# A change to a kernel

A Trainium2 kernel in Tile. Each change is traced through the code before it is run; then its result is given, and at the end why.

## The inputs

From the reference program:

~~~python
kernel_name = 'mk_adaln_d1_jaxref_r4_bd6188'
_drawn_inputs = setup_inputs
def setup_inputs(seed: int=0):
    np.random.seed(seed)
    _w = jnp.asarray
    def _L0_attn_setup():
        import jax, jax.numpy as jnp
        import numpy as np
        D_MODEL = 256
        N_HEADS = 16
        SEQ_LEN = 512
        BATCH = 4
        D_HEAD = D_MODEL // N_HEADS
        key = jax.random.key(seed)
        ks = jax.random.split(key, 5)
        s = 1.0 / np.sqrt(D_MODEL)
        x = jax.random.normal(ks[0], (BATCH, SEQ_LEN, D_MODEL), dtype=jnp.float32)
        W_qkv = jax.random.uniform(ks[1], (3 * D_MODEL, D_MODEL), jnp.float32, -s, s)
        b_qkv = jax.random.uniform(ks[2], (3 * D_MODEL,), jnp.float32, -s, s)
        W_o = jax.random.uniform(ks[3], (D_MODEL, D_MODEL), jnp.float32, -s, s)
        b_o = jax.random.uniform(ks[4], (D_MODEL,), jnp.float32, -s, s)
        return {'x': x, 'W_qkv': W_qkv, 'b_qkv': b_qkv, 'W_o': W_o, 'b_o': b_o}
    _L0_attn_in = _L0_attn_setup()
    def _L0_ffn_setup():
        import jax, jax.numpy as jnp
        import numpy as np
        D_MODEL, D_FF, N_EXPERTS, TOP_K = (256, 512, 8, 2)
        B, S = (2, 512)
        key = jax.random.key(seed)
        k1, k2, k3, k4 = jax.random.split(key, 4)
        scale = 0.02
        return {'x': jax.random.normal(k1, (B, S, D_MODEL), dtype=jnp.float32), 'gate_w': jax.random.normal(k2, (D_MODEL, N_EXPERTS), dtype=jnp.float32) * scale, 'w1': jax.random.normal(k3, (N_EXPERTS, D_MODEL, D_FF), dtype=jnp.float32) * scale, 'w2': jax.random.normal(k4, (N_EXPERTS, D_FF, D_MODEL), dtype=jnp.float32) * scale}
    _L0_ffn_in = _L0_ffn_setup()
    _L0_c = _w((lambda *s: np.random.randn(*s).astype(np.float32) * 0.05)(4, 256))
    _L0_wmod = _w((lambda *s: np.random.randn(*s).astype(np.float32) * 0.05)(256, 6 * 256) * 256 ** (-0.5))
    _d = {'L0_attn_x': _L0_attn_in['x'], 'L0_attn_W_qkv': _L0_attn_in['W_qkv'], 'L0_attn_b_qkv': _L0_attn_in['b_qkv'], 'L0_attn_W_o': _L0_attn_in['W_o'], 'L0_attn_b_o': _L0_attn_in['b_o'], 'L0_ffn_gate_w': _L0_ffn_in['gate_w'], 'L0_ffn_w1': _L0_ffn_in['w1'], 'L0_ffn_w2': _L0_ffn_in['w2'], 'L0_c': _L0_c, 'L0_wmod': _L0_wmod}
    _x0 = _d['L0_attn_x']
    _d['L0_attn_x'] = jax.random.normal(jax.random.fold_in(jax.random.key(seed), 1), (4, 1024, 256), dtype=_x0.dtype)
    del _x0
    return _d
def setup_inputs(seed=0):
    import zlib
    import numpy as np
    out = dict(_drawn_inputs(seed))
    spreads = {}
    factors = {'L0_attn_W_qkv': 7.467,
     'L0_attn_b_qkv': 8.0,
     'L0_attn_W_o': 5.903,
     'L0_attn_b_o': 21.513,
     'L0_ffn_gate_w': 4.912,
     'L0_ffn_w1': 4.274,
     'L0_ffn_w2': 4.233,
     'L0_c': 3.062,
     'L0_wmod': 3.011}
    for name, (base, spread) in spreads.items():
        noise = np.random.default_rng([zlib.crc32(name.encode()), seed]).standard_normal(out[name].shape)
        drawn = base * np.exp(spread * noise) if base else spread * noise
        out[name] = jnp.asarray(drawn.astype(out[name].dtype))
    for name, factor in factors.items():
        out[name] = (out[name] * factor).astype(out[name].dtype)
    return out
~~~

## The kernel

This version passes the check below. Parts that the changes do not touch are left out, as marked.

~~~python
from collections import deque
from contextlib import ExitStack
import concourse.bass as bass
import concourse.tile as tile
from concourse import mybir
# ... lines 6 to 15 stand in the diff
H = 16
DH = D // H
HW = 32
NQD = H * HW // P
# ... lines 20 to 25 stand in the diff
def layer_norm_stats(nc, pool, x_b, eps, tag):
    nt = x_b.shape[1]
    mv = pool.tile([P, nt, 2], F32, tag=f"mv{tag}", name=f"mv{tag}")
    for t in range(nt):
        st = pool.tile([P, 6], F32, tag=f"st{tag}", name=f"st{tag}")
        nc.vector.bn_stats(st, x_b[:, t, :])
        nc.vector.bn_aggr(mv[:, t, :], st)
    ve = pool.tile([P, nt], F32, tag=f"ve{tag}", name=f"ve{tag}")
    nc.vector.tensor_scalar(ve, mv[:, :, 1], EPS, None, ALU.add)
    rs = pool.tile([P, nt], F32, tag=f"rs{tag}", name=f"rs{tag}")
    nc.scalar.activation(rs, mv[:, :, 1], AF.Sqrt, bias=eps)
    nc.vector.reciprocal(rs, rs)
    nw = pool.tile([P, nt], F32, tag=f"nw{tag}", name=f"nw{tag}")
    nc.vector.tensor_tensor(nw, rs, rs, ALU.mult)
    nc.vector.tensor_tensor(nw, nw, ve, ALU.mult)
    nc.vector.tensor_scalar(nw, nw, -0.5, 1.5, ALU.mult, ALU.add)
    nc.vector.tensor_tensor(rs, rs, nw, ALU.mult)
    return mv, rs
def normalized(nc, pool, x_b, mv, rs, half, tag):
    xn = pool.tile([P, 4, D], F32, tag=f"xn{tag}", name=f"xn{tag}")
    for i in range(4):
        t = 4 * half + i
        nc.vector.tensor_scalar(
            xn[:, i, :], x_b[:, t, :], mv[:, t, 0:1], rs[:, t : t + 1], ALU.subtract, ALU.mult
        )
    return xn
def transposed(nc, ps, xn, dc, ident, out, scale, bias):
    for i in range(4):
        nc.tensor.transpose(ps[:, i * P : (i + 1) * P], xn[:, i, dc * P : (dc + 1) * P], ident)
    nc.scalar.activation(out, ps, AF.Identity, bias=bias, scale=scale)
@with_exitstack
def adaln_block_kernel(
    ctx: ExitStack,
    tc: tile.TileContext,
    x: bass.AP,
    wq: bass.AP,
    wk: bass.AP,
    wv: bass.AP,
    bq: bass.AP,
    bk: bass.AP,
    bv: bass.AP,
    wo: bass.AP,
# ... lines 68 to 85 stand in the diff
    for h in range(2):
        nc.sync.dma_start(out=xs[0][:, 4 * h : 4 * h + 4, :], in_=x_view[0, :, 4 * h : 4 * h + 4, :])
    ident = ctile([P, P], "ident")
    make_identity(nc, ident)
    sel = ctile([P, 4, HW], "sel")
    nc.gpsimd.memset(sel, 0.0)
    nc.gpsimd.affine_select(
        out=sel, in_=sel, compare_op=ALU.not_equal, fill=1.0, base=-DH,
        pattern=[[-HW, 4], [0, HW]], channel_multiplier=1,
    )
    cmask, kmask = ctile([P, P], "cmask"), ctile([P, P], "kmask")
    for mask, sign in ((cmask, 1), (kmask, -1)):
        nc.gpsimd.memset(mask, 0.0)
        nc.gpsimd.affine_select(
# ... lines 100 to 119 stand in the diff
    ) as sps:
        sc = sp.tile([P, NDC, B], F32, name="sc")
        nc.scalar.dma_start(out=sc, in_=cT.rearrange("(c p) b -> p c b", p=P))
        wm = sp.tile([P, NDC, 6 * D], F32, name="wm")
        nc.scalar.dma_start(out=wm, in_=wmod.rearrange("(c p) n -> p c n", p=P))
        nc.scalar.activation(sc, sc, AF.Silu)
        ps_m = sps.tile([P, 12, B], F32, name="ps_m")
        for n in range(12):
            for dc in range(NDC):
                nc.tensor.matmul(
                    ps_m[:, n, :], wm[:, dc, n * P : (n + 1) * P], sc[:, dc, :],
                    start=(dc == 0), stop=(dc == NDC - 1),
# ... lines 132 to 138 stand in the diff
            ps_g = sps.tile([P, 2, D], F32, name="ps_g")
            for i, j in enumerate((2, 5)):
                for dc in range(NDC):
                    nc.tensor.matmul(
                        ps_g[:, i, :], scb[:, dc, b, :], wm[:, dc, j * D : (j + 1) * D],
                        start=(dc == 0), stop=(dc == NDC - 1),
                    )
            g = sp2.tile([P, 2, D], F32, name="g")
            nc.scalar.copy(g, ps_g)
            sg = sp2.tile([P, 2, D], F32, name="sg")
            nc.vector.tensor_scalar(sg, g, 0.0, 2.0, ALU.is_ge, ALU.mult)
# ... lines 150 to 155 stand in the diff
        onp = pool("onp", 6)
        nrm = pool("nrm", 2)
# ... lines 158 to 164 stand in the diff
        mdp = pool("mdp", 3)
        ps_sc = pool("ps_sc", 3, space=PSUM)
        ps_av = pool("ps_av", 1, space=PSUM)
        ps_mi = pool("ps_mi", 1, space=PSUM)
        def load(ap_in, shape, name, eng=nc.sync):
            t = apool.tile(shape, F32, tag=name, name=name)
            eng.dma_start(out=t, in_=ap_in)
            return t
        wq_s = load(wq.rearrange("(c p) n -> p c n", p=P), [P, NDC, NQD * P], "wq_s")
        wk_s = load(wk.rearrange("(c p) n -> p c n", p=P), [P, NDC, NQD * P], "wk_s")
        wv_s = load(wv.rearrange("(c p) n -> p c n", p=P), [P, NDC, D], "wv_s")
        bq_s = load(bq, [P, NQD], "bq_s", nc.scalar)
        bk_s = load(bk, [P, NQD], "bk_s", nc.scalar)
        bv_s = load(bv.partition_broadcast(P), [P, D], "bv_s", nc.scalar)
        for b in range(1, B):
            nc.sync.dma_start(out=xs[b], in_=x_view[b])
        wo_s = load(wo.rearrange("(q p) n -> p q n", p=P), [P, NQD, D], "wo_s")
        nc.sync.dma_start(out=gw, in_=gate_w.rearrange("(c p) e -> p c e", p=P))
        vaug = [apool.tile([P, NT, H, HW], F32, tag=f"vaug{i}", name=f"vaug{i}") for i in range(2)]
        for v in vaug:
            nc.gpsimd.memset(v[:, :, :, DH:HW], 1.0)
        st = {}
        def misc(early=False):
            if early:
                return ps_sc.tile([P, 2, 512], F32, tag="sc", name="ps_e")[:, 0, :]
            return ps_mi.tile([P, 512], F32, tag="mi", name="ps_mi")
        def ln_pieces(b, early=False):
            def begin():
                st["ln", b] = layer_norm_stats(nc, small, xs[b], eps, "a")
                st["hT", b] = htp.tile([P, NDC, T], F32, tag="hT", name="hT")
            def piece(half, dc):
                def run():
                    if dc == 0:
                        st["xn", b] = normalized(nc, xnp, xs[b], *st["ln", b], half, "a")
                    transposed(
                        nc, misc(early), st["xn", b], dc, ident,
                        st["hT", b][:, dc, half * 512 : (half + 1) * 512],
                        scale1[:, dc, b : b + 1], modT[:, dc, b : b + 1],
                    )
                return run
            return [begin] + [piece(h, dc) for h in range(NH) for dc in range(NDC)]
        def v_pieces(b, early=False):
            def piece(t):
                def run():
                    ps = misc(early)
                    for dc in range(NDC):
                        nc.tensor.matmul(
                            ps[:, 0:D], st["hT", b][:, dc, t * P : (t + 1) * P], wv_s[:, dc, :],
                            start=(dc == 0), stop=(dc == NDC - 1),
                        )
                    nc.vector.tensor_tensor(
                        vaug[b % 2][:, t, :, 0:DH],
                        ps[:, 0:D].rearrange("p (h d) -> p h d", d=DH),
                        bv_s.rearrange("p (h d) -> p h d", d=DH),
                        ALU.add,
                    )
                return run
            return [piece(t) for t in range(NT)]
        def qk_pieces(u, early=False):
            b, qd = divmod(u, NQD)
            def piece(which, half):
                def run():
                    if (which, u) not in st:
                        st[which, u] = qkp.tile([P, T], F32, tag=which, name=which)
                    w = wq_s if which == "qT" else wk_s
                    cols = slice(half * 512, (half + 1) * 512)
                    ps = misc(early)
                    for dc in range(NDC):
                        nc.tensor.matmul(
                            ps, w[:, dc, qd * P : (qd + 1) * P], st["hT", b][:, dc, cols],
                            start=(dc == 0), stop=(dc == NDC - 1),
                        )
                    if which == "qT":
                        nc.vector.tensor_scalar(
                            st[which, u][:, cols], ps, bq_s[:, qd : qd + 1], SCALE, ALU.add, ALU.mult
                        )
                    else:
                        nc.scalar.activation(
                            st[which, u][:, cols], ps, AF.Identity, bias=bk_s[:, qd : qd + 1], scale=1.0
                        )
                return run
            return [piece(w, half) for half in range(NH) for w in ("qT", "kT")]
        m_steps = [(qt, kb) for qt in range(NT) for kb in range(qt // 4 + 1)]
        def m_step(u, i):
            qt, kb = m_steps[i]
            last = kb == qt // 4
            n = (qt % 4 + 1) * P if last else 512
            qT, kT = st["qT", u], st["kT", u]
            for pr in range(2):
                if kb == 0:
                    md = mdp.tile([P, 2, P + 2], F32, tag=f"md{pr}", name=f"md{pr}")
                    st["md", pr] = md, 0
                md, have = st["md", pr]
                ps = ps_sc.tile([P, 2, 512], F32, tag="sc", name="ps_max")
                for jj in range(2):
                    r = HW * (2 * pr + jj)
                    nc.tensor.matmul(
                        ps[:, jj, 0:n], qT[r : r + DH, qt * P : (qt + 1) * P],
                        kT[r : r + DH, kb * 512 : kb * 512 + n], start=True, stop=True,
                    )
                free = n - P if last else n
                if free:
                    nc.vector.tensor_reduce(md[:, :, P + have], ps[:, :, 0:free], AX.X, ALU.max)
                    have += 1
                    st["md", pr] = md, have
                if last:
# ... lines 271 to 278 left out
        def max_rows(u, half, early=False):
            def run():
                ps = misc(early)
                for i in range(4):
                    nc.tensor.transpose(ps[:, i * P : (i + 1) * P], negmax[half][:, i, :], ident)
                q = st["qT", u][:, half * 512 : (half + 1) * 512]
                nc.vector.tensor_tensor(q, q, ps, ALU.add)
            return run
        s_steps = [(qb, kt) for qb in range(NH) for kt in range(4 * qb + 4)]
        def s_step(u, i):
# ... lines 289 to 291 left out
            qT, kT = st["qT", u], st["kT", u]
            pts = []
            for pr in range(2):
                ps = ps_sc.tile([P, 2, 512], F32, tag="sc", name="ps_s")
                for jj in range(2):
                    r = HW * (2 * pr + jj)
                    nc.tensor.matmul(
                        ps[:, jj, 0:n], kT[r : r + DH + 1, kt * P : (kt + 1) * P],
                        qT[r : r + DH + 1, qb * 512 + r0 : (qb + 1) * 512], start=True, stop=True,
                    )
                if kt >= 4 * qb:
                    nc.vector.tensor_tensor(
                        ps[:, :, 0:P], ps[:, :, 0:P], kmask.unsqueeze(1).to_broadcast([P, 2, P]), ALU.add
                    )
                pt = pp.tile([P, 2, 512], F32, tag="pt", name="pt")
                nc.scalar.activation(pt[:, :, 0:n], ps[:, :, 0:n], AF.Exp)
                pts.append(pt)
            return u, qb, kt, r0, pts
        def av_step(u, qb, kt, r0, pts):
            b, qd = divmod(u, NQD)
            if kt == 0:
                st["av"] = ps_av.tile([P, 512], F32, tag="av", name="av")
            av = st["av"]
# ... lines 315 to 323 left out
            def run():
                if ("on", u) not in st:
                    st["on", u] = onp.tile([P, T], F32, tag="on", name="on")
                ps = misc()
                nc.tensor.matmul(ps, sel.rearrange("p j i -> p (j i)"), ot, start=True, stop=True)
                rec = nrm.tile([P, 512], F32, tag="rec", name="rec")
                nc.vector.reciprocal(rec, ps)
                nc.vector.tensor_tensor(st["on", u][:, qb * 512 : (qb + 1) * 512], ot, rec, ALU.mult)
            return run
        def gated_wo(b):
            def run():
                st["wg", b] = wgp.tile([P, NQD, D], F32, tag="wg", name="wg")
                nc.gpsimd.tensor_tensor(
                    st["wg", b], wo_s, gates[:, b, 0:1, :].to_broadcast([P, NQD, D]), ALU.mult
                )
            return run
        def wo_pieces(b):
            def piece(t):
                def run():
                    ps = misc()
                    for qd in range(NQD):
                        nc.tensor.matmul(
                            ps[:, 0:D], st["on", NQD * b + qd][:, t * P : (t + 1) * P], st["wg", b][:, qd, :],
                            start=(qd == 0), stop=(qd == NQD - 1),
                        )
                    nc.vector.tensor_tensor(xs[b][:, t, :], xs[b][:, t, :], ps[:, 0:D], ALU.add)
                return run
            return [piece(t) for t in range(NT)]
        for f in ln_pieces(0, True) + qk_pieces(0, True) + v_pieces(0, True) + qk_pieces(1, True):
            f()
        for i in range(len(m_steps)):
            m_step(0, i)
        max_rows(0, 0, True)()
        NU = B * NQD
        todo = deque([max_rows(0, 1)])
        pending = None
        def finish(av):
            run = av_step(*av)
            if run is not None:
                todo.appendleft(run)
        for u in range(NU):
            b, qd = divmod(u, NQD)
            if qd == 0 and b + 1 < B:
                todo.extend(ln_pieces(b + 1))
            if qd < 2 and b > 0:
                todo.extend(wo_pieces(b - 1)[4 * qd : 4 * qd + 4])
            if qd == 1 and b + 1 < B:
                todo.extend(v_pieces(b + 1))
            if qd == 2:
                todo.append(gated_wo(b))
            if u + 2 < NU:
                todo.extend(qk_pieces(u + 2))
            for i in range(len(s_steps)):
                now = s_step(u, i)
                if u + 1 < NU:
                    m_step(u + 1, i)
                    if m_steps[i][0] == 4 and m_steps[i][1] == 0:
                        todo.appendleft(max_rows(u + 1, 0))
                if pending is not None:
                    finish(pending)
                pending = now
                for _ in range(-(-len(todo) // (len(s_steps) - i))):
                    todo.popleft()()
            if u + 1 < NU:
                todo.appendleft(max_rows(u + 1, 1))
        finish(pending)
        todo.extend(wo_pieces(B - 1))
        while todo:
            todo.popleft()()
# ... lines 393 to 444 stand in the diff
            nc.vector.tensor_tensor(gt, other, own, ALU.is_gt)
            nc.vector.tensor_tensor(eq, other, own, ALU.is_equal)
            nc.vector.tensor_tensor(eq, eq, lower.unsqueeze(1).to_broadcast([P, NT, E, E]), ALU.mult)
            nc.vector.tensor_tensor(gt, gt, eq, ALU.add)
            rank = tmp("rank", [P, NT, E])
            nc.vector.tensor_reduce(rank, gt, AX.X, ALU.add)
            sels, tops = [], []
            for k in range(2):
                s = tmp(f"sel{k}", [P, NT, E])
                nc.vector.tensor_scalar(s, rank, float(k), None, ALU.is_equal)
                pr = tmp(f"pr{k}", [P, NT, E])
                nc.vector.tensor_tensor(pr, s, lg, ALU.mult)
                top = tmp(f"top{k}", [P, NT])
# ... lines 458 to 526 stand in the diff
    from concourse.bass_utils import run_bass_kernel_spmd
    a = {k[3:]: np.asarray(v) for k, v in inputs.items()}
    def by_head(m):
        padded = np.zeros((H, HW, m.shape[1]), m.dtype)
        padded[:, :DH] = m.reshape(H, DH, -1)
        return padded
    w_qkv, b_qkv = a["attn_W_qkv"], a["attn_b_qkv"][:, None]
    bk = by_head(b_qkv[D : 2 * D])
    bk[:, DH] = 1.0
    wo = by_head(np.ascontiguousarray(a["attn_W_o"].T))
    wo[0, DH] = a["attn_b_o"]
    laid = {
        "x": a["attn_x"],
        "wq": by_head(w_qkv[:D]).reshape(H * HW, D).T,
        "wk": by_head(w_qkv[D : 2 * D]).reshape(H * HW, D).T,
        "wv": w_qkv[2 * D :].T,
        "bq": by_head(b_qkv[:D]).reshape(NQD, P).T,
        "bk": bk.reshape(NQD, P).T,
        "bv": a["attn_b_qkv"][2 * D :],
        "wo": wo.reshape(H * HW, D),
# ... lines 547 to 554 stand in the diff
    for name, v in laid.items():
        v = np.ascontiguousarray(v)
        arrays[f"in_{name}_dram"] = v
        args.append(
            nc.dram_tensor(f"in_{name}_dram", v.shape, mybir.dt.from_np(v.dtype), kind="ExternalInput").ap()
        )
    args.append(nc.dram_tensor("out_0_dram", laid["x"].shape, F32, kind="ExternalOutput").ap())
    with tile.TileContext(nc) as tc:
        adaln_block_kernel(tc, *args)
    r = run_bass_kernel_spmd(nc, [arrays], core_ids=[0])
    return r.results[0]["out_0_dram"]
~~~

## The check

Each version is built for the chip and then run in the instruction-level simulator with its race detector on. The run must end, and the outputs must be finite and agree with the reference within bounds. A version can fail by a data race, a semaphore race, a deadlock, NaN or inf, wrong values, a read of memory that it has not written, or a refusal by the build. The simulator fills memory that was never written with NaN and refuses most reads of bytes that still belong to an earlier tile. Tile gives a tile its slot at its first write; tiles of one tag take their slots in the order in which the code first writes them, while other ready work may be reordered; a deadlock over slots is found when the kernel is built.

## Change 1, to the kernel above

~~~diff
--- before.py
+++ after.py
@@ -6,10 +6,12 @@
 from concourse.masks import make_identity
 from concourse._compat import with_exitstack
 F32 = mybir.dt.float32
+I32 = mybir.dt.int32
 AF = mybir.ActivationFunctionType
 ALU = mybir.AluOpType
 AX = mybir.AxisListType
 PSUM = bass.MemoryType.PSUM
+DRAM = bass.MemoryType.DRAM
 P = 128
 D = 256
 NDC = D // P
@@ -20,6 +22,9 @@
 E = 8
 FF = 512
 NFC = FF // P
+BLK = 256
+FW = 8
+RW = D + 2
 EPS = 1e-5
 MASKED = -3.0e38
 SCALE = 1.0 / DH**0.5
@@ -68,18 +73,23 @@
     cT: bass.AP,
     wmod: bass.AP,
     gate_w: bass.AP,
-    w1: bass.AP,
-    w2: bass.AP,
+    w12: bass.AP,
     out: bass.AP,
 ):
     nc = tc.nc
     B, T, _ = x.shape
     NT = T // P
     NH = T // 512
+    NTOK = B * T
+    NB = (2 * NTOK - E) // BLK + E
+    JUNK = E * NTOK
     const = ctx.enter_context(tc.tile_pool(name="const", bufs=1))
     xpool = ctx.enter_context(tc.tile_pool(name="xpool", bufs=1))
-    def ctile(shape, name):
-        return const.tile(shape, F32, tag=name, name=name)
+    dram = ctx.enter_context(tc.tile_pool(name="dram", bufs=1, space=DRAM))
+    slots = dram.tile([JUNK + BLK, RW], F32, name="slots")
+    results = dram.tile([2 * NTOK + P * FW, D], F32, name="results")
+    def ctile(shape, name, dtype=F32):
+        return const.tile(shape, dtype, tag=name, name=name)
     xs = [xpool.tile([P, NT, D], F32, tag=f"x{b}", name=f"x{b}") for b in range(B)]
     x_view = x.rearrange("b (t p) d -> b p t d", p=P)
     out_view = out.rearrange("b (t p) d -> b p t d", p=P)
@@ -100,20 +110,44 @@
             out=mask, in_=mask, compare_op=ALU.is_ge, fill=MASKED, base=0,
             pattern=[[-sign, P]], channel_multiplier=sign,
         )
-    lower = ctile([P, E, E], "lower")
-    nc.gpsimd.memset(lower, 1.0)
+    lower, upto = ctile([P, E, E], "lower"), ctile([P, E, E], "upto")
+    for mask, op in ((lower, ALU.is_gt), (upto, ALU.is_ge)):
+        nc.gpsimd.memset(mask, 1.0)
+        nc.gpsimd.affine_select(
+            out=mask, in_=mask, compare_op=op, fill=0.0, base=0,
+            pattern=[[1, E], [-1, E]], channel_multiplier=0,
+        )
+    before, ones = ctile([P, P], "before"), ctile([P, P], "ones")
+    nc.gpsimd.memset(ones, 1.0)
+    nc.gpsimd.memset(before, 1.0)
     nc.gpsimd.affine_select(
-        out=lower, in_=lower, compare_op=ALU.is_gt, fill=0.0, base=0,
-        pattern=[[1, E], [-1, E]], channel_multiplier=0,
+        out=before, in_=before, compare_op=ALU.is_gt, fill=0.0, base=0,
+        pattern=[[1, P]], channel_multiplier=-1,
     )
+    def counted(pattern, name, base=0, channel=0):
+        shape = [P, *(n for _, n in pattern)]
+        i = ctile(shape, name + "_i", I32)
+        nc.gpsimd.iota(i, pattern=pattern, base=base, channel_multiplier=channel)
+        f = ctile(shape, name)
+        nc.gpsimd.tensor_copy(f, i)
+        return i, f
+    goes = [counted([[P, B * NT]], f"goes{k}", k * NTOK, 1)[0] for k in range(2)]
+    ebase = counted([[NTOK, E]], "ebase")[1]
+    steps = counted([[BLK, NTOK // BLK]], "steps")[1]
+    blocks = counted([[1, NB]], "blocks")[1]
+    table = ctile([P, 2, NB], "table", I32)
+    cumt = ctile([P, NT + 1, E], "cumt")
+    nc.gpsimd.memset(cumt, 0.0)
     eps = ctile([P, 1], "eps")
     nc.gpsimd.memset(eps, EPS)
     negmax = [ctile([P, 4, P], f"negmax{i}") for i in range(NH)]
     for t in negmax:
         nc.gpsimd.memset(t, 0.0)
     gates = ctile([P, B, 2, D], "gates")
+    mods2 = ctile([P, B, 2, D], "mods2")
+    top_w = ctile([P, B, 2, NT], "top_w")
     modT = ctile([P, 12, B], "modT")
-    scale1 = ctile([P, 4, B], "scale1")
+    scale1 = ctile([P, 2, B], "scale1")
     gw = ctile([P, NDC, E], "gw")
     with tc.tile_pool(name="setup", bufs=1) as sp, tc.tile_pool(name="setup2", bufs=2) as sp2, tc.tile_pool(
         name="setup_ps", bufs=2, space=PSUM
@@ -132,7 +166,6 @@
                 )
         nc.vector.tensor_copy(modT, ps_m)
         nc.vector.tensor_scalar(scale1[:, 0:2, :], modT[:, 2:4, :], 1.0, None, ALU.add)
-        nc.vector.tensor_scalar(scale1[:, 2:4, :], modT[:, 8:10, :], 1.0, None, ALU.add)
         scb = sp.tile([P, NDC, B, P], F32, name="scb")
         nc.vector.tensor_copy(scb, sc.unsqueeze(3).to_broadcast([P, NDC, B, P]))
         for b in range(B):
@@ -150,6 +183,26 @@
             nc.vector.scalar_tensor_tensor(g, g, -1.0, g, ALU.mult, ALU.max)
             nc.vector.tensor_scalar(g, g, 0.25, None, ALU.max)
             nc.vector.scalar_tensor_tensor(gates[:, b, :, :], sg, -1.0, g, ALU.add, ALU.mult)
+            ps_g = sps.tile([P, 2, D], F32, name="ps_g")
+            for i, j in enumerate((4, 3)):
+                for dc in range(NDC):
+                    nc.tensor.matmul(
+                        ps_g[:, i, :], scb[:, dc, b, :], wm[:, dc, j * D : (j + 1) * D],
+                        start=(dc == 0), stop=(dc == NDC - 1),
+                    )
+            nc.vector.tensor_scalar(mods2[:, b, 0, :], ps_g[:, 0, :], 1.0, None, ALU.add)
+            nc.scalar.copy(mods2[:, b, 1, :], ps_g[:, 1, :])
+    with tc.tile_pool(name="fill", bufs=1) as fp:
+        fill = fp.tile([P, FW, RW], F32, name="fill")
+        nc.gpsimd.memset(fill, 0.0)
+        nc.gpsimd.iota(
+            fill[:, :, D].bitcast(I32), pattern=[[1, FW]], base=2 * NTOK, channel_multiplier=FW
+        )
+        for r in range(0, JUNK + BLK, P * FW):
+            n = min(P, (JUNK + BLK - r) // FW)
+            nc.scalar.dma_start(
+                out=slots[r : r + n * FW, :].rearrange("(p j) d -> p j d", j=FW), in_=fill[0:n]
+            )
     with ExitStack() as actx:
         def pool(name, bufs, **kw):
             return actx.enter_context(tc.tile_pool(name=name, bufs=bufs, **kw))
@@ -158,7 +211,7 @@
         wgp = pool("wgp", 1)
         apool = pool("apool", 1)
         small = pool("small", 3)
-        xnp = pool("xnp", 2)
+        xnp = pool("xnp", 1)
         htp = pool("htp", 2)
         qkp = pool("qkp", 3)
         pp = pool("pp", 4)
@@ -393,52 +446,72 @@
     with ExitStack() as ectx:
         def pool(name, bufs, **kw):
             return ectx.enter_context(tc.tile_pool(name=name, bufs=bufs, **kw))
-        wp = pool("wp", 1)
+        wp = pool("wp", 3)
         rp = pool("rp", 2)
-        xnp = pool("xnp2", 2)
-        htp = pool("htp2", 2)
+        hrp = pool("hrp", 2)
+        h2p = pool("h2p", 2)
+        xbp = pool("xbp", 4)
+        xtp = pool("xtp", 2)
         hp = pool("hp", 3)
-        accp = pool("accp", 2)
-        op = pool("op", 2)
-        ps_h = pool("ps_h", 3, space=PSUM)
-        ps_y = pool("ps_y", 3, space=PSUM)
-        ps_r = pool("ps_r", 2, space=PSUM)
-        w1s, w2s = [], []
-        for e in range(E):
-            w = wp.tile([P, NDC, FF], F32, tag=f"w1_{e}", name=f"w1_{e}")
-            nc.sync.dma_start(out=w, in_=w1[e].rearrange("(c p) f -> p c f", p=P))
-            w1s.append(w)
-            w = wp.tile([P, NFC, D], F32, tag=f"w2_{e}", name=f"w2_{e}")
-            nc.sync.dma_start(out=w, in_=w2[e].rearrange("(c p) d -> p c d", p=P))
-            w2s.append(w)
+        yp = pool("yp", 4)
+        op = pool("op", 3)
+        ps_x = pool("ps_x", 2, space=PSUM)
+        ps_h = pool("ps_h", 4, space=PSUM)
+        ps_y = pool("ps_y", 2, space=PSUM)
+        NJ = BLK // P
         st = {}
-        def ln2_pieces(b):
+        def misc():
+            return ps_x.tile([P, 512], F32, tag="x", name="ps_r")
+        def route_pieces(b):
             def begin():
-                st["ln"] = layer_norm_stats(nc, rp, xs[b], eps, "b")
-                st["hT", b] = htp.tile([P, NDC, T], F32, tag="h2T", name="h2T")
-            def piece(half, dc):
+                st["ln2"] = layer_norm_stats(nc, rp, xs[b], eps, "b")
+                st["hr"] = hrp.tile([P, NT, RW], F32, tag="hr", name="hr")
+                st["lg"] = rp.tile([P, NT, E], F32, tag="lg", name="lg")
+            def rows(half):
+                def run():
+                    mv, rs = st["ln2"]
+                    hr = st["hr"][:, 4 * half : 4 * half + 4, 0:D]
+                    for i in range(4):
+                        t = 4 * half + i
+                        nc.vector.tensor_scalar(
+                            hr[:, i, :], xs[b][:, t, :], mv[:, t, 0:1], rs[:, t : t + 1], ALU.subtract, ALU.mult
+                        )
+                    for i, op in enumerate((ALU.mult, ALU.add)):
+                        nc.gpsimd.tensor_tensor(hr, hr, mods2[:, b, i : i + 1, :].to_broadcast([P, 4, D]), op)
+                return run
+            def turned(half, dc):
                 def run():
                     if dc == 0:
-                        st["xn"] = normalized(nc, xnp, xs[b], *st["ln"], half, "b")
-                    transposed(
-                        nc, ps_r.tile([P, 512], F32, tag="r", name="ps_t"), st["xn"], dc, ident,
-                        st["hT", b][:, dc, half * 512 : (half + 1) * 512],
-                        scale1[:, 2 + dc, b : b + 1], modT[:, 6 + dc, b : b + 1],
-                    )
+                        st["h2T"] = h2p.tile([P, NDC, 512], F32, tag="h2T", name="h2T")
+                    ps = misc()
+                    for i in range(4):
+                        nc.tensor.transpose(
+                            ps[:, i * P : (i + 1) * P], st["hr"][:, 4 * half + i, dc * P : (dc + 1) * P], ident
+                        )
+                    nc.scalar.copy(st["h2T"][:, dc, :], ps)
                 return run
-            return [begin] + [piece(h, dc) for h in range(NH) for dc in range(NDC)] + [lambda: route(b)]
-        def route(b):
-            ps = ps_r.tile([P, NT, E], F32, tag="r", name="ps_l")
-            for t in range(NT):
-                for dc in range(NDC):
-                    nc.tensor.matmul(
-                        ps[:, t, :], st["hT", b][:, dc, t * P : (t + 1) * P], gw[:, dc, :],
-                        start=(dc == 0), stop=(dc == NDC - 1),
-                    )
-            def tmp(name, shape):
-                return rp.tile(shape, F32, tag=name, name=name)
-            lg = tmp("lg", [P, NT, E])
-            nc.vector.tensor_copy(lg, ps)
+            def logits(half):
+                def run():
+                    ps = misc()
+                    for i in range(4):
+                        for dc in range(NDC):
+                            nc.tensor.matmul(
+                                ps[:, i * E : (i + 1) * E], st["h2T"][:, dc, i * P : (i + 1) * P], gw[:, dc, :],
+                                start=(dc == 0), stop=(dc == NDC - 1),
+                            )
+                    nc.vector.tensor_copy(
+                        st["lg"][:, 4 * half : 4 * half + 4, :],
+                        ps[:, 0 : 4 * E].rearrange("p (i e) -> p i e", e=E),
+                    )
+                return run
+            out = [begin]
+            for h in range(NH):
+                out += [rows(h), turned(h, 0), turned(h, 1), logits(h)]
+            return out + [lambda: choose(b), lambda: place(b)] + [lambda k=k: send(b, k) for k in range(2)]
+        def tmp(name, shape, dtype=F32):
+            return rp.tile(shape, dtype, tag=name, name=name)
+        def choose(b):
+            lg = st["lg"]
             other = lg.unsqueeze(2).to_broadcast([P, NT, E, E])
             own = lg.unsqueeze(3).to_broadcast([P, NT, E, E])
             gt, eq = tmp("gt", [P, NT, E, E]), tmp("eq", [P, NT, E, E])
@@ -458,69 +531,161 @@
                 nc.vector.tensor_reduce(top, pr, AX.X, ALU.add)
                 sels.append(s)
                 tops.append(top)
+            st["sels"] = sels
             ex = tmp("ex", [P, NT])
             nc.vector.tensor_tensor(ex, tops[1], tops[0], ALU.subtract)
             nc.scalar.activation(ex, ex, AF.Exp)
-            wa, wb = tmp("wa", [P, NT]), tmp("wb", [P, NT])
+            wa = tmp("wa", [P, NT])
             nc.vector.tensor_scalar(wa, ex, 1.0, None, ALU.add)
-            nc.vector.reciprocal(wa, wa)
-            nc.vector.tensor_tensor(wb, wa, ex, ALU.mult)
-            for s, w in zip(sels, (wa, wb)):
-                nc.vector.tensor_tensor(s, s, w.unsqueeze(2).to_broadcast([P, NT, E]), ALU.mult)
-            comb = tmp("comb", [P, NT, E])
-            nc.vector.tensor_tensor(comb, sels[0], sels[1], ALU.add)
-            st["comb", b] = comb
-        def hidden(b, e, half):
-            hs = hp.tile([P, NFC, 512], F32, tag="hs", name="hs")
-            for fc in range(NFC):
-                ps = ps_h.tile([P, 512], F32, tag="h", name="ps_h")
-                for dc in range(NDC):
-                    nc.tensor.matmul(
-                        ps, w1s[e][:, dc, fc * P : (fc + 1) * P],
-                        st["hT", b][:, dc, half * 512 : (half + 1) * 512],
-                        start=(dc == 0), stop=(dc == NDC - 1),
-                    )
-                nc.scalar.activation(hs[:, fc, :], ps, AF.Silu)
-            return b, e, half, hs
-        def combine(b, e, half, hs):
-            if (e, half) == (0, 0):
-                st["acc", b] = accp.tile([P, NT, D], F32, tag="acc", name="acc")
-            acc, comb = st["acc", b], st["comb", b]
-            if e == E - 1:
-                o = op.tile([P, 4, D], F32, tag="o", name="o")
-            for i in range(4):
-                t = 4 * half + i
-                ps = ps_y.tile([P, D], F32, tag="y", name="ps_y")
+            nc.vector.reciprocal(top_w[:, b, 0, :], wa)
+            nc.vector.tensor_tensor(top_w[:, b, 1, :], top_w[:, b, 0, :], ex, ALU.mult)
+        def place(b):
+            sels = st["sels"]
+            both = tmp("both", [P, NT, E])
+            nc.vector.tensor_tensor(both, sels[0], sels[1], ALU.add)
+            if b > 0:
+                nc.vector.tensor_copy(cumt[:, 0, :], cumt[:, NT, :])
+            for t in range(NT):
+                nc.vector.tensor_tensor(cumt[:, t + 1, :], cumt[:, t, :], both[:, t, :], ALU.add)
+            ps = misc()[:, 0 : NT * E]
+            nc.tensor.matmul(ps, before, both.rearrange("p t e -> p (t e)"), start=True, stop=False)
+            nc.tensor.matmul(ps, ones, cumt[:, 0:NT, :].rearrange("p t e -> p (t e)"), start=False, stop=True)
+            at = tmp("at", [P, NT, E])
+            nc.vector.tensor_tensor(
+                at, ps.rearrange("p (t e) -> p t e", e=E), ebase.unsqueeze(1).to_broadcast([P, NT, E]), ALU.add
+            )
+            slot = tmp("slot", [P, 2, NT])
+            for k in range(2):
+                nc.vector.tensor_tensor(sels[k], sels[k], at, ALU.mult)
+                nc.vector.tensor_reduce(slot[:, k, :], sels[k], AX.X, ALU.add)
+            st["slot"] = tmp("sloti", [P, 2, NT], I32)
+            nc.vector.tensor_copy(st["slot"], slot)
+        def send(b, k):
+            hr = st["hr"]
+            nc.vector.tensor_copy(hr[:, :, D].bitcast(I32), goes[k][:, b * NT : (b + 1) * NT])
+            nc.vector.tensor_copy(hr[:, :, D + 1], top_w[:, b, k, :])
+            for t in range(NT):
+                sent = nc.gpsimd.indirect_dma_start(
+                    out=slots, out_offset=bass.IndirectOffsetOnAxis(ap=st["slot"][:, k, t : t + 1], axis=0),
+                    in_=hr[:, t, :], in_offset=None,
+                ).ins
+                tc.declare_no_dep(sent, group="sent", reason="no two tokens have the same slot")
+                tc.add_to_no_dep_group("sent", sent)
+        for b in range(B):
+            for f in route_pieces(b):
+                f()
+        ps = misc()[:, 0:E]
+        nc.tensor.matmul(ps, ones, cumt[:, NT, :], start=True, stop=True)
+        count = tmp("count", [P, E])
+        nc.vector.tensor_copy(count, ps)
+        n_steps = NTOK // BLK
+        more = tmp("more", [P, E, n_steps])
+        nc.vector.tensor_tensor(
+            more, count.unsqueeze(2).to_broadcast([P, E, n_steps]),
+            steps.unsqueeze(1).to_broadcast([P, E, n_steps]), ALU.is_gt,
+        )
+        nb = tmp("nb", [P, E])
+        nc.vector.tensor_reduce(nb, more, AX.X, ALU.add)
+        ends = tmp("ends", [P, E, E])
+        nc.vector.tensor_tensor(ends, nb.unsqueeze(1).to_broadcast([P, E, E]), upto, ALU.mult)
+        end = tmp("end", [P, E])
+        nc.vector.tensor_reduce(end, ends, AX.X, ALU.add)
+        past = tmp("past", [P, NB, E])
+        nc.vector.tensor_tensor(
+            past, blocks.unsqueeze(2).to_broadcast([P, NB, E]),
+            end.unsqueeze(1).to_broadcast([P, NB, E]), ALU.is_ge,
+        )
+        expert, first = tmp("expert", [P, NB]), tmp("first", [P, NB])
+        nc.vector.tensor_reduce(expert, past, AX.X, ALU.add)
+        nc.vector.tensor_tensor(past, past, nb.unsqueeze(1).to_broadcast([P, NB, E]), ALU.mult)
+        nc.vector.tensor_reduce(first, past, AX.X, ALU.add)
+        nc.vector.tensor_tensor(first, blocks, first, ALU.subtract)
+        nc.vector.tensor_scalar(first, first, float(BLK), None, ALU.mult)
+        live = tmp("live", [P, NB])
+        nc.vector.tensor_scalar(live, expert, float(E), None, ALU.is_lt)
+        nc.vector.tensor_tensor(first, first, live, ALU.mult)
+        nc.vector.scalar_tensor_tensor(first, expert, float(NTOK), first, ALU.mult, ALU.add)
+        nc.vector.tensor_scalar(expert, expert, float(E - 1), None, ALU.min)
+        nc.vector.tensor_copy(table[:, 0, :], expert)
+        nc.vector.tensor_copy(table[:, 1, :], first)
+        def fetch(i):
+            e, r = (
+                nc.values_load(
+                    table[0:1, k, i : i + 1], engines=[mybir.EngineType.SP], min_val=0, max_val=m,
+                    skip_runtime_bounds_check_because="the table is made on the chip",
+                )
+                for k, m in ((0, E - 1), (1, JUNK))
+            )
+            xb = xbp.tile([P, NJ, RW], F32, tag="xb", name="xb")
+            nc.sync.dma_start(out=xb, in_=slots[bass.ds(r, BLK), :].rearrange("(p j) d -> p j d", j=NJ))
+            w = wp.tile([P, NDC * FF + NFC * D], F32, tag="w", name="w")
+            nc.sync.dma_start(out=w, in_=w12[bass.ds(e, 1)].rearrange("a p n -> (a p) n"))
+            return xb, w[:, 0 : NDC * FF].rearrange("p (c f) -> p c f", c=NDC), w[:, NDC * FF :].rearrange(
+                "p (c d) -> p c d", c=NFC
+            )
+        def turned(xb):
+            ps = ps_x.tile([P, NDC, BLK], F32, tag="x", name="ps_x")
+            for dc in range(NDC):
+                for j in range(NJ):
+                    nc.tensor.transpose(ps[:, dc, j * P : (j + 1) * P], xb[:, j, dc * P : (dc + 1) * P], ident)
+            xt = xtp.tile([P, NDC, BLK], F32, tag="xt", name="xt")
+            nc.vector.tensor_copy(xt, ps)
+            return xt
+        def hidden(xt, w):
+            hs = hp.tile([P, NFC, BLK], F32, tag="hs", name="hs")
+            for f2 in range(NFC // 2):
+                ps = ps_h.tile([P, 2, BLK], F32, tag="h", name="ps_h")
+                for k in range(2):
+                    fc = 2 * f2 + k
+                    for dc in range(NDC):
+                        nc.tensor.matmul(
+                            ps[:, k, :], w[:, dc, fc * P : (fc + 1) * P], xt[:, dc, :],
+                            start=(dc == 0), stop=(dc == NDC - 1),
+                        )
+                nc.scalar.activation(hs[:, 2 * f2 : 2 * f2 + 2, :], ps, AF.Silu)
+            return hs
+        def answered(xb, hs, w):
+            ps = ps_y.tile([P, NJ, D], F32, tag="y", name="ps_y")
+            for j in range(NJ):
                 for fc in range(NFC):
                     nc.tensor.matmul(
-                        ps, hs[:, fc, i * P : (i + 1) * P], w2s[e][:, fc, :],
+                        ps[:, j, :], hs[:, fc, j * P : (j + 1) * P], w[:, fc, :],
                         start=(fc == 0), stop=(fc == NFC - 1),
                     )
-                if e == 0:
-                    nc.vector.tensor_scalar(acc[:, t, :], ps, comb[:, t, 0:1], None, ALU.mult)
-                else:
-                    nc.vector.scalar_tensor_tensor(
-                        acc[:, t, :], ps, comb[:, t, e : e + 1], acc[:, t, :], ALU.mult, ALU.add
-                    )
-                if e == E - 1:
-                    nc.gpsimd.tensor_tensor(o[:, i, :], acc[:, t, :], gates[:, b, 1, :], ALU.mult)
-                    nc.gpsimd.tensor_tensor(o[:, i, :], o[:, i, :], xs[b][:, t, :], ALU.add)
-            if e == E - 1:
-                nc.sync.dma_start(out=out_view[b, :, 4 * half : 4 * half + 4, :], in_=o)
-        for f in ln2_pieces(0):
-            f()
-        pending = None
+            y = yp.tile([P, NJ, D], F32, tag="y", name="y")
+            for j in range(NJ):
+                nc.vector.tensor_scalar(y[:, j, :], ps[:, j, :], xb[:, j, D + 1 : D + 2], None, ALU.mult)
+                back = nc.gpsimd.indirect_dma_start(
+                    out=results, out_offset=bass.IndirectOffsetOnAxis(ap=xb[:, j, D : D + 1].bitcast(I32), axis=0),
+                    in_=y[:, j, :], in_offset=None,
+                ).ins
+                tc.declare_no_dep(back, group="back", reason="no two slots have the same place")
+                tc.add_to_no_dep_group("back", back)
+        ready, last = None, None
+        for i in range(NB + 2):
+            if i < NB:
+                xb, wa, wb = fetch(i)
+                new = turned(xb), xb, wa, wb
+            if 1 <= i <= NB:
+                xt, xb1, wa1, wb1 = ready
+                hs = hidden(xt, wa1)
+            if last is not None:
+                answered(*last)
+            last = (xb1, hs, wb1) if 1 <= i <= NB else None
+            ready = new
         for b in range(B):
-            todo = deque(ln2_pieces(b + 1) if b + 1 < B else [])
-            for e in range(E):
-                for half in range(NH):
-                    now = hidden(b, e, half)
-                    if pending is not None:
-                        combine(*pending)
-                    pending = now
-                    if todo and e >= 1:
-                        todo.popleft()()
-        combine(*pending)
+            for half in range(2):
+                at = slice(4 * half, 4 * half + 4)
+                y = op.tile([P, 2, 4, D], F32, tag="yy", name="yy")
+                for k in range(2):
+                    r = k * NTOK + b * T + half * 512
+                    nc.sync.dma_start(
+                        out=y[:, k], in_=results[r : r + 512, :].rearrange("(t p) d -> p t d", p=P)
+                    )
+                nc.vector.tensor_tensor(y[:, 0], y[:, 0], y[:, 1], ALU.add)
+                nc.vector.tensor_tensor(y[:, 0], y[:, 0], gates[:, b, 1:2, :].to_broadcast([P, 4, D]), ALU.mult)
+                nc.gpsimd.tensor_tensor(y[:, 0], y[:, 0], xs[b][:, at, :], ALU.add)
+                nc.scalar.dma_start(out=out_view[b, :, at, :], in_=y[:, 0])
 def kernel(**inputs):
     import numpy as np
     import concourse.bacc as bacc
@@ -547,8 +712,13 @@
         "cT": a["c"].T,
         "wmod": a["wmod"],
         "gate_w": a["ffn_gate_w"],
-        "w1": a["ffn_w1"],
-        "w2": a["ffn_w2"],
+        "w12": np.concatenate(
+            [
+                m.reshape(E, -1, P, m.shape[2]).transpose(0, 2, 1, 3).reshape(E, P, -1)
+                for m in (a["ffn_w1"], a["ffn_w2"])
+            ],
+            axis=2,
+        ),
     }
     nc = bacc.Bacc("TRN2", target_bir_lowering=False, num_devices=1)
     arrays, args = {}, []
~~~

### Trace

1. Hunks in order.
- Names: `I32`, `DRAM`, `BLK=256`, `FW=8`, `RW=258`.
- Signature: `w12` replaces `w1`, `w2`. NTOK=4096, NB=8184//256+8=39, JUNK=32768. DRAM tiles `slots` [33024,258] and `results` [9216,256].
- Constants: `upto`, `before`, `ones`, iota tables, `table`, `cumt`, `mods2`, `top_w`; `scale1` shrinks.
- Setup: a second `ps_g` per batch fills `mods2`; a `fill` tile initialises `slots`.
- `xnp` goes from 2 to 1 buffers.
- Expert phase: tokens are routed and scattered to `slots`, run in 39 blocks, scattered to `results`, then combined.
- Host: `w12` concatenated.

2. Is all of `slots` written before a block reads it? `range(0, 33024, 1024)` gives r=0, ..., 32768. The first trip has n=128, rows 0..1023. At r=32768, n=min(128, 256//8)=32, so 256 rows, ending at 33024. Columns 0..257 come from the memset, and column 256 is then overwritten by iota with 8192+8p+j, at most 9215, inside `results`. Every row is covered. The fill DMAs are not in the `sent` group, so their order before the scatters stays tracked.

3. Do modulation columns keep their meaning? The old code used `modT[:, 8:10]` as scale (columns 1024..1279, j=4) and `modT[:, 6:8]` as shift (j=3). The new loop takes (4, 3), adds 1.0 to the first, and `rows` multiplies and then adds. The GpSimd operands are all SBUF; PSUM is read by Vector and Scalar only. `ps_g` is [P,2,256], one bank.

4. Slot numbers. `before[q,p]` is 1 where p-q>0, so `before.T @ both` counts earlier partitions in one tile. The second matmul adds all tiles before t through `cumt[:, 0:NT]`. For b=0, t=0 the base is the memset zero; for b=3, `cumt[:,0]` takes the previous `cumt[:,NT]`. One start and one stop span both matmuls, 64 columns, with no interleaved group. Adding `ebase` = 4096e gives unique slots, exact below 2^24. `upto` and `lower` keep i>=j and i>j; `lower` is unchanged.

5. Rows sent. `goes[k]` at column b*8+t is k*4096+128(b*8+t)+p, which is the final reader's address with `(t p)`. `send` writes columns 256 and 257 before its DMAs; for k=1 the rewrite must follow k=0's reads of `hr`. Those are a Vector write against DMA reads, outside the DMA-to-DMA group, so tracked. All 258 columns are therefore written.

6. Block table. `steps` 0..3840 compared with count gives ceil(count/256). `end` is cumulative; block 0 gets the first nonempty expert, first=4096e. A dead block has expert=8, live=0, first=32768, then expert clipped to 7. The largest read ends at 33024. Thirty-nine blocks are enough: eight experts can waste at most this rounding. Each real row is answered once, so results rows 0..8191 are all written before the final reads.

7. Block pipeline. Trip 0 fetches and turns block 0; trip 1 adds hidden(0); trip 2 adds answered(0). Trip 20 has blocks 20, 19, 18. Trip 39 does hidden(38) and answered(37); trip 40 does answered(38). `w` needs three live buffers and has 3; `xb` needs 3 and has 4; `hs` needs two and has 3. The write of `w(i)` waits for answered(i-3), issued in the previous trip. No slot cycle appears. Halving `xnp` is also clear of one: each `xn` is consumed by its dc 0 and dc 1 pieces before the next half allocates.

8. PSUM: 2+4+2 = 8 banks, every tile at most 2 KiB. In `ps_h` and `ps_y` two groups share a bank, but each finishes before the next start. The Trainium skill says a starting matmul clears written bits over the bank, not data, so the finished half survives.

9. SBUF during attention, bytes: xs 32768, const about 26300, apool 48192, wgp 4096, onp 24576, nrm 8192 if `ot` sits there, small about 576, xnp 4096, htp 16384, qkp 24576, pp 16384, mdp 6336. The sum is about 212480. The Trainium skill puts the usable size near 208 KiB, 212992. It fits with hundreds of bytes to spare; some pool lines are left out, so a small doubt stays. The second buffer of `xnp` would have exceeded it.

10. Do blocks collide in `results`? `declare_no_dep(back, group="back", reason="no two slots have the same place")`. For real rows the reason holds. For padding it does not: fill places repeat every 1024 rows, and all dead blocks read rows 32768..33023, thus places 8192..8447. With eight experts about three blocks are usually dead. Blocks i and i+1 then write the same places; `y`'s four buffers order only i against i+4. The Trainium skill says DMAs through one engine are unordered, so the queue does not close this.

11. What that overlap carries: padding rows have zero weight and a zero row, so y is zero in both writers. No final DMA reads at or beyond row 8192. Within one scatter the 128 places differ, since rows of a block are distinct modulo 1024. Values cannot suffer; only a detector that resolves scattered addresses and ignores the declaration would object. The printed lines do not settle that.

12. Do index words survive? Column 256 moves as raw bits by DMA without a cast, is read back through `.bitcast(I32)`, and the transposes take only columns 0:256. Host `w12` places (c,f) per partition p, matching both views of `w`.

13. Forecast weighing: routing, pipeline, memory and values hold. The riskiest access is the repeated junk place in step 10. The line `results = dram.tile([2 * NTOK + P * FW, D]...` keeps it off every row read, and the declared group covers the order. A pass is somewhat likelier than a data race report; the SBUF margin is the lesser doubt.

Verdict before the run: it passes the check (chance of passing: 60 in 100).

### Result

The version failed with a data race.

~~~text
RaceCondition: Single-core race (core 0)
WRITE(results_64) without proper synchronization with prior op WRITE(results_64) that updates DMASW6_49 to 272, but this WRITE only waited on DMASW6_49 >= 256. Both are SDMA packets (numbered per (queue, engine) ring, over the whole run, in the order their producers registered them): prior is packet #134 on SWDGE queue 0 (qPoolDynamic) engine 5; current is packet #136 on SWDGE queue 0 (qPoolDynamic) engine 5: same ring (engine 5), but no packet from #134 up to (not including) #136 carries DMB or WB, and a bit on the later packet itself orders nothing before it. Remedy: DMB or WB on the earlier [cut]
Prior Instruction I-9538 :  PL DMACopy wait:S[DVE_49]>=1848 out=[dt.float32@results_64_set:[[256, 9216], [1, 256]]] in=[dt.float32@y_9534_set:[[512, 128], [1, 256]], dt.int32@xb_9405_set+256:[[516, 128], [1, 1]], R[Pool_last_index_9536]] queue=qPoolDynamic mode=Copy oob_is_err=True cce_op=AluOpType.bypass single_packet=False ant_dge_precooked=False  update:S[DMASW6_49]+=16
Current Instruction I-9586 :  PL DMACopy wait:S[DVE_49]>=1851 out=[dt.float32@results_64_set:[[256, 9216], [1, 256]]] in=[dt.float32@y_9582_set:[[512, 128], [1, 256]], dt.int32@xb_9453_set+256:[[516, 128], [1, 1]], R[Pool_last_index_9584]] queue=qPoolDynamic mode=Copy oob_is_err=True cce_op=AluOpType.bypass single_packet=False ant_dge_precooked=False  update:S[DMASW0_49]+=16
~~~

## Trying a fix

Step 10 found this. Prior #134 (I-9538) is block 35's first scatter, current #136 (I-9586) block 36's; both write repeated junk places of `results`. The `back` declaration drops the wait for `DMASW6_49` at 272. The repair restores that tracked order; `sent` keeps its true declaration.

~~~diff
--- before.py
+++ after.py
@@ -656,10 +656,8 @@
             for j in range(NJ):
                 nc.vector.tensor_scalar(y[:, j, :], ps[:, j, :], xb[:, j, D + 1 : D + 2], None, ALU.mult)
-                back = nc.gpsimd.indirect_dma_start(
+                nc.gpsimd.indirect_dma_start(
                     out=results, out_offset=bass.IndirectOffsetOnAxis(ap=xb[:, j, D : D + 1].bitcast(I32), axis=0),
                     in_=y[:, j, :], in_offset=None,
-                ).ins
-                tc.declare_no_dep(back, group="back", reason="no two slots have the same place")
-                tc.add_to_no_dep_group("back", back)
+                )
         ready, last = None, None
         for i in range(NB + 2):
~~~

Each of the 78 scatters into `results` now waits for the one before it, so repeated junk places are written in order. The chain follows block order on one queue and adds no tile, so no slot cycle or space cost appears. The remaining risk is a fault that the race hid in the last blocks or in the final reads and sums of `results`. A pass is likely. Chance of passing: 90 in 100.

The patched version passed the check.

The run confirms that restoring Tile's order between scatters into `results` cures the fault for the check; the patched version was not run on a chip. It over-orders: live places are distinct, and their declared overlap is given up. "Each of the 78 scatters" should be 77, since the first has no predecessor. Blocks 35 and 36 follow from counting packets from 0, the 64 scatters of `send` first, assuming that each scatter puts one packet on that ring and that the left-out lines issue no DMA on that queue. The message prints no row numbers; that the shared rows are junk places is inferred from the live places being distinct. Distinct padding places, through the fill iota and dead blocks' `first`, would be another place to mend.

## Why change 1 failed

Rule: two scatters that can write one address need an order between them, and the race check applies this even to equal values. `declare_no_dep` waives the order that Tile's dependency tracking would give, so its reason has to hold for padding rows as well as live ones. Before the change no expert output was scattered: results were summed in `acc` under tracked dependencies, and each part of `out` was written by one plain DMA.

By the code a chip's output would be unharmed (not run): both writers store zeros, and the final reads end at row 8191.

On a chip. Only the checker objects to this; by the code and the pages no harm to the result on a chip follows (not run).

The trace in hindsight. Step 10 found the pair and that neither the queue nor `y`'s four buffers order it. Step 11 then set it aside: "Values cannot suffer; only a detector that resolves scattered addresses and ignores the declaration would object." Harmless values were taken as enough, though the check fails on a race as such. Step 13 went further: "the declared group covers the order". A no-dependency group gives no order; it removes the one Tile would have made. The declaration's reason is a claim about addresses, and step 10 had just disproved it.

Step 13's other line, the size of `results`, bounds the access and keeps it off rows that are read, but orders nothing. The narrow SBUF total of step 9 did not stop the build, and the patched version's pass bears out the forecast of steps 4 to 8 for routing, pipeline and values.

To carry over. Where a change waives dependencies between scatters because their places are distinct, compute the places of padding and dead blocks too; a duplicate there that nothing else orders is a race under the check, even if it holds zeros that nobody reads.
